# A change to a kernel

A Trainium2 kernel in raw Bass. Each change is traced through the code before it is run; then its result is given, and at the end why.

## The inputs

The reference program's inputs, by name, type and shape:

~~~text
x: float32 [32, 128, 128]
ctx_1024: float32 [32, 128, 128]
mask_BxS2_fk1: float32 [32, 128]
L0_xattn_Wq: float32 [128, 128]
L0_xattn_bq: float32 [128]
L0_xattn_Wk: float32 [128, 128]
L0_xattn_bk: float32 [128]
L0_xattn_Wv: float32 [128, 128]
L0_xattn_bv: float32 [128]
L0_xattn_Wo: float32 [128, 128]
L0_xattn_bo: float32 [128]
L0_ffn_gate_w: float32 [32, 128]
L0_ffn_w1: float32 [32, 128, 96]
L0_ffn_w3: float32 [32, 128, 96]
L0_ffn_w2: float32 [32, 96, 128]
L0_ffn_e_bias: float32 [32]
L1_xattn_Wq: float32 [128, 1024]
L1_xattn_Wk: float32 [128, 1024]
L1_xattn_Wv: float32 [128, 1024]
L1_xattn_Wo: float32 [1024, 128]
L1_ffn_gate_w: float32 [128, 8]
L1_ffn_w1: float32 [8, 128, 64]
L1_ffn_w3: float32 [8, 128, 64]
L1_ffn_w2: float32 [8, 64, 128]
L1_ffn_ws1: float32 [128, 128]
L1_ffn_ws3: float32 [128, 128]
L1_ffn_ws2: float32 [128, 128]
~~~

## The kernel

This version passes the check below. Parts that the changes do not touch are left out, as marked.

~~~python
import concourse.bass as bass
from concourse import mybir
from contextlib import ExitStack
import math
import numpy as np
F32 = mybir.dt.float32
F32R = mybir.dt.float32r
F16 = mybir.dt.float16
I32 = mybir.dt.int32
U32 = mybir.dt.uint32
ACT = mybir.ActivationFunctionType
ALU = mybir.AluOpType
AX = mybir.AxisListType
B, S, D = 32, 128, 128
P = 128
H = 16
D0, D1 = D // H, 64
GB = 4
G = B // GB
EPS = 1e-5
E0, I0, K0 = 32, 96, 4
E1, I1, K1, HS = 8, 64, 2, 128
TINY = 1e-37
LIFT = 64.0
LN_LIFT = math.log(LIFT)
NONE = -1e30
# ... lines 27 to 29 left out
NPR = 3
NB0 = 3
SPREADS = 13
def fill_of(s):
    g, at = divmod(s + FILL0, 8)
    if at < 5 and 0 <= g < G:
        return g, at
    return None
def fills_before(s):
    return sum(1 for t in range(-FILL0, s) if fill_of(t))
def attention0(nc, mem, psum, x_all, ctx_all, const, w, dram):
    NP = 2 * B
    FIRST, LAST = -FILL0, NP + 5
    scale = float(np.float32(1.0) / np.sqrt(np.float32(D0)))
    lifted = LN_LIFT / scale
    def sb(name, shape, dt=F32):
        return mem.enter_context(nc.sbuf_tensor(f"{name}_a0", shape, dt))
    def sem(name):
        return mem.enter_context(nc.semaphore(f"{name}_a0"))
# ... lines 49 to 63 left out
    T_BANK, M_BANK, PV, F_BANK = psum[:, 0:4, :], psum[:, 4:6, :], psum[:, 6, :], psum[:, 7, :]
    ATT_T, OUT = PV[:, 144:272], PV[:, 272:400]
# ... lines 66 to 73 left out
    with nc.Block() as block:
        @block.sync
        def _(sp):
            def spill_queries(g):
                sp.wait_ge(s_lo, 5 * g + 3)
                if g >= 2:
                    sp.wait_ge(s_spread, SPREADS * 16 * (g - 1))
                sp.dma_start(narrow_q[g % 2], q_hl[:, :, :]).then_inc(s_spill_q, 16)
            def spill_keys(g):
                sp.wait_ge(s_lo, 5 * g + 4)
                sp.dma_start(narrow_k[g % 2], k_hl[:, :, :]).then_inc(s_spill_k, 16)
            def spread_queries(g):
                if g and g < NB0:
                    sp.wait_ge(s_clear, g + 1)
                sp.wait_ge(s_spill_q, 16 * g + 16)
                if g >= NB0:
                    sp.wait_ge(s_sc, 8 * (g - NB0) + 8)
                halves = narrow_q[g % 2].rearrange("(r i d) l n -> i (d l) r n", r=4, i=4)
                for i in range(4):
                    for t in range(2):
                        sp.dma_start(q_pad[32 * i + t:32 * i + 32:2, g % NB0, :, i, :], halves[i]).then_inc(s_spread, 16)
                others = q_pad[3:4, g % NB0, :, 1:4, :].rearrange("o r i n -> o r (i n)")
                sp.dma_start(others, nothing[:, :].unsqueeze(1).broadcast_to([1, 4, 1536])).then_inc(s_spread, 16)
            def spread_keys(g):
                sp.wait_ge(s_spill_k, 16 * g + 16)
                halves = narrow_k[g % 2].rearrange("(r p) l n -> l p r n", p=32)
                for t in range(4):
                    skip = int(t == 3)
                    sp.dma_start(k_x[t + 4 * skip::4, g % NB0, :, :], halves[t % 2, skip:32]).then_inc(s_spread, 16)
# ... lines 103 to 117 left out
            def scores(s):
                b, j = divmod(s, 2)
                tok = slice(b % GB * P, (b % GB + 1) * P)
                par = b // GB % NB0
                pe.wait_ge(s_row[b % 4], 16 * (b // 4 + 1))
                if s >= 2:
                    pe.wait_ge(s_exp_hi, s - 1)
                for r in (2 * j, 2 * j + 1):
                    last_ = nc.tensor.matmul(T_BANK[:, 2 * (s % 2) + r % 2, :], k_x[:, par, r, tok], q_pad[:, par, r, :, tok],
                                             start=True, stop=True)
                last_.then_inc(s_sc, 1)
# ... lines 129 to 143 left out
            def transpose_maxima(b, s):
                pe.wait_ge(s_max, 2 * b + 2)
                if b:
                    pe.wait_ge(s_nmt, b)
                if n := fills_before(s):
                    pe.wait_ge(s_lo, n)
                nc.tensor.transpose(F_BANK[0:H, 0:P], negmax[:, b % 2, :], ident[:]).then_inc(s_nmt_mm, 1)
# ... lines 151 to 168 left out
            def transpose_att(b):
                pe.wait_ge(s_att, b + 1)
                nc.tensor.transpose(ATT_T, att[:, :], ident[:]).then_inc(s_att_mm, 1)
            def project(b):
                pe.wait_ge(s_att_t, b + 1)
                nc.tensor.matmul(OUT, att_t[:, :], w["wo"][:, :], start=True, stop=False)
                nc.tensor.matmul(OUT, const["ones"][:, :], w["bo"][:, :], start=False, stop=True).then_inc(s_out, 1)
# ... lines 176 to 276 left out
            def statistics(g, t):
                if g == 1 and t == 0:
                    dve.wait_ge(const["s_rest"], 32)
                if g and t == 0:
                    dve.wait_ge(s_mv, g)
                last_ = nc.vector.bn_stats(stats[:, t, :], x_all[:, (g * GB + t) * D:(g * GB + t + 1) * D])
                if t == GB - 1:
                    last_.then_inc(s_stats, 1)
            def aggregate(g):
                dve.wait_ge(s_stats, g + 1)
                if g:
                    dve.wait_ge(s_xhat, g)
                for t in range(GB):
                    last_ = nc.vector.bn_aggr(meanvar[:, t, :], stats[:, t, :])
                last_.then_inc(s_mv, 1)
# ... lines 292 to 309 left out
            def maxima(s):
                b, j = divmod(s, 2)
                dve.wait_ge(s_mm, s + 1)
                if j == 0 and b >= 2:
                    dve.wait_ge(s_nmt_mm, b - 1)
                nc.vector.tensor_reduce(negmax[:, b % 2, 8 * j:8 * j + 8], M_BANK.rearrange("p r (i k) -> p (r i) k", k=P),
                                        AX.X, ALU.max, negate=True).then_inc(s_max, 1)
            def normalise(b):
                dve.wait_ge(s_pv, 2 * b + 2)
                o = PV[:, 0:H * (D0 + 1)].rearrange("p (h d) -> p h d", d=D0 + 1)
                nc.vector.reciprocal(rden[:, :], o[:, :, D0]).then_inc(s_rden, 1)
                dve.wait_ge(s_rden, b + 1)
                if b:
                    dve.wait_ge(s_att_mm, b)
                nc.vector.tensor_tensor(att[:, :].rearrange("p (h d) -> p h d", d=D0), o[:, :, 0:D0],
                                        rden[:, :].unsqueeze(2).broadcast_to([P, H, D0]),
                                        ALU.mult).then_inc(s_att, 1)
            def add(b):
                dve.wait_ge(s_out, b + 1)
                x_b = x_all[:, b * D:(b + 1) * D]
                nc.vector.tensor_tensor(x_b, OUT, x_b, ALU.add).then_inc(s_x, 1)
# ... lines 331 to 360 left out
        @block.gpsimd
        def _(pool):
            def deviation(g):
                pool.wait_ge(s_mv, g + 1)
                nc.gpsimd.tensor_tensor(vareps[:, :], meanvar[:, :, 1], const["eps"][:, :].broadcast_to([P, GB]),
                                        ALU.add).then_inc(s_rstd, 1)
                pool.wait_ge(s_rstd, 2 * g + 1)
                nc.gpsimd.tensor_tensor(rstd[:, :], vareps[:, :], const["power"][:, :].broadcast_to([P, GB]),
                                        ALU.pow).then_inc(s_rstd, 1)
            def normal(g, t):
                pool.wait_ge(s_rstd, 2 * g + 2)
                if g:
                    pool.wait_ge(s_fill, 5 * (g - 1) + 1)
                last_ = nc.gpsimd.tensor_scalar(xhat[:, t, :], x_all[:, (g * GB + t) * D:(g * GB + t + 1) * D],
                                                meanvar[:, t, 0:1], rstd[:, t:t + 1], ALU.subtract, ALU.mult)
                if t == GB - 1:
                    last_.then_inc(s_xhat, 1)
# ... lines 378 to 380 left out
            for s in range(FIRST, LAST):
# ... lines 382 to 390 left out
                if 0 <= s < NP:
                    pool.wait_ge(s_exp_hi, s + 1)
                    nc.gpsimd.tensor_tensor(p_lo[:, s % RING0, :], probs[:, s % NPR, :], p_hi[:, s % RING0, :],
                                            ALU.subtract).then_inc(s_plo, 1)
# ... lines 395 to 401 left out
    def fills(group, names):
        return [(n[0], (group, int(n[1:] or 0))) for n in names.split()] if 0 <= group < G else []
# ... lines 404 to 426 left out
def combined1(s):
    g, at = divmod(s + 21, 8)
    b = g * GB + at // 2 - 1
    return b if at % 2 == 1 and GB <= b < B else None
def places1(first, last):
    place, n = {}, 0
    for s in range(first, last):
        for part in work1(s):
            for item in part:
                place[item] = (n % RING1, n // RING1)
                n += 1
    return place
def attention1(nc, mem, psum, x_all, const, w, rows_y, chosen, kept, gate, y, comb_t):
    NP = 2 * B
    FIRST, LAST = -18, NP + 10
    HD = D1
    scale = float(np.float32(1.0) / np.sqrt(np.float32(HD)))
    place = places1(FIRST, LAST)
    def sb(name, shape, dt=F32):
        return mem.enter_context(nc.sbuf_tensor(f"{name}_a1", shape, dt))
    def sem(name):
        return mem.enter_context(nc.semaphore(f"{name}_a1"))
# ... lines 449 to 462 left out
    T_BANK, M_BANK, PV = psum[:, 0:2, :], psum[:, 2:4, :], psum[:, 4:6, 0:4 * (HD + 1)]
    SHARED = [psum[:, 6 + n, :] for n in range(RING1)]
# ... lines 465 to 478 left out
    def lane(part, i):
        return slice(part * 512 + i * P, part * 512 + (i + 1) * P)
    with nc.Block() as block:
        @block.sync
        def _(sp):
            for g in range(G):
                if g >= 2:
                    sp.wait_ge(s_sc, 8 * (g - 2) + 8)
                for n in range(2):
                    for part, k_half in enumerate((k_a, k_b)):
                        sp.dma_start(k_half[:, g % 2, 4 * n:4 * n + 4, :], keys[g, n, :, part]).then_inc(s_keys[g % 2], 16)
                if g >= 2:
                    sp.wait_ge(s_pv, 8 * (g - 2) + 8)
                for n in range(2):
                    sp.dma_start(v_x[:, g % 2, 2 * n:2 * n + 2, :, :], vals[g, n]).then_inc(s_vals[g % 2], 16)
        @block.tensor
        def _(pe):
            def await_free(item):
                bank, n = place[item]
                pe.wait_ge(s_free[bank], n + 1)
# ... lines 499 to 517 left out
            def maxima(s):
# ... lines 519 to 525 left out
                for i in range(4):
                    for part in range(2):
                        rows = slice(64 * part, 64 * part + 64)
                        last_ = nc.tensor.matmul(M_BANK[:, part, i * P:(i + 1) * P], q_a[rows, par, 4 * j + i, tok],
                                                 k_a[rows, par, 4 * j + i, tok], start=True, stop=True)
                last_.then_inc(s_mm, 1)
            def values(s):
# ... lines 533 to 609 left out
            def exponentials(s):
                act.wait_ge(s_sc, s + 1)
                if s >= 3:
                    act.wait_ge(s_pv, s - 2)
                pair = T_BANK.rearrange("p a n -> p (a n)")
                nc.scalar.activation(probs[:, s % 3, :], pair, ACT.Exp, scale=scale).then_inc(s_exp, 1)
# ... lines 616 to 659 left out
        def _(dve):
            def combine(b):
                dve.wait_ge(s_fetch[b % NF1], 64 * (b // NF1 + 1))
                x_b = x_all[:, b * D:(b + 1) * D]
                for k in range(K0):
                    if k:
                        dve.wait_ge(s_add, 3 * b + k)
                    last_ = nc.vector.scalar_tensor_tensor(x_b, fetched[:, b % NF1, k, :], chosen["share"][:, b, k:k + 1], x_b,
                                                           ALU.mult, ALU.add)
                    last_.then_inc(s_add if k < K0 - 1 else s_whole, 1)
            def statistics(g):
                dve.wait_ge(s_whole, GB * g + GB)
                for t in range(GB):
                    last_ = nc.vector.bn_stats(stats[:, t, :], x_all[:, (g * GB + t) * D:(g * GB + t + 1) * D])
                last_.then_inc(s_stats, 1)
                dve.wait_ge(s_stats, g + 1)
                if g:
                    dve.wait_ge(s_xhat, g)
                for t in range(GB):
                    last_ = nc.vector.bn_aggr(meanvar[:, t, :], stats[:, t, :])
                last_.then_inc(s_mv, 1)
# ... lines 681 to 704 left out
            def maxima(s):
                b, j = divmod(s, 2)
                dve.wait_ge(s_mm, s + 1)
                if j == 0 and b >= 2:
                    bank, n = place[("nmt", b - 2)]
                    dve.wait_ge(s_full[bank], n + 1)
                out = negmax[:, b % 2, :].rearrange("p (a c) -> p a c", c=64)[:, :, 4 * j:4 * j + 4]
                nc.vector.tensor_reduce(out, M_BANK.rearrange("p a (i k) -> p a i k", k=P), AX.X, ALU.max,
                                        negate=True).then_inc(s_max, 1)
            def attention_out(s):
                b, j = divmod(s, 2)
                dve.wait_ge(s_pv, s + 1)
                o = PV.rearrange("p n (i d) -> p n i d", d=HD + 1)
                nc.vector.tensor_scalar(den[:, :, :], o[:, :, :, HD], TINY, None, ALU.max).then_inc(s_den, 1)
                dve.wait_ge(s_den, s + 1)
                nc.vector.reciprocal(rden[:, :, :], den[:, :, :]).then_inc(s_rden, 1)
# ... lines 721 to 728 left out
            def after(instruction):
                done[0] += 1
                instruction.then_inc(s_choice, 1)
                dve.wait_ge(s_choice, done[0])
            def statistics2(g):
                bank, n = place[("out", GB * g + GB - 1)]
                dve.wait_ge(s_free[bank], n + 1)
                if g:
                    dve.wait_ge(s_xhat2, g)
                for t in range(GB):
                    last_ = nc.vector.bn_stats(stats2[:, t, :], x_all[:, (g * GB + t) * D:(g * GB + t + 1) * D])
                last_.then_inc(s_stats2, 1)
                dve.wait_ge(s_stats2, g + 1)
                for t in range(GB):
                    last_ = nc.vector.bn_aggr(meanvar2[:, t, :], stats2[:, t, :])
                last_.then_inc(s_mv2, 1)
# ... lines 745 to 757 left out
            def share(g):
                after(nc.vector.scalar_tensor_tensor(earned[:, :, :], marked[:, :, 0:E1], 1.5 * NONE, biased[:, :, 0:E1],
                                                     ALU.is_lt, ALU.mult))
                after(nc.vector.tensor_reduce(total[:, :], earned[:, :, :], AX.X, ALU.add))
                after(nc.vector.reciprocal(total[:, :], total[:, :]))
                if g:
                    bank, n = place[("m", g - 1)]
                    dve.wait_ge(s_full[bank], n + 1)
                for half in range(2):
                    last_ = nc.vector.tensor_tensor(comb[:, :, half, 0:E1], earned[:, :, :],
                                                    total[:, :].unsqueeze(2).broadcast_to([P, GB, E1]), ALU.mult)
                last_.then_inc(s_comb, 1)
# ... lines 770 to 780 left out
            for s in range(FIRST, LAST):
# ... lines 782 to 790 left out
                b = combined1(s)
                if b is not None:
                    combine(b)
                if s % 8 == 4 and 1 <= (s + 12) // 8 < G:
# ... lines 795 to 801 left out
        @block.gpsimd
        def _(pool):
            def normal(g):
                pool.wait_ge(s_mv, g + 1)
                nc.gpsimd.tensor_tensor(vareps[:, :], meanvar[:, :, 1], const["eps"][:, :].broadcast_to([P, GB]),
                                        ALU.add).then_inc(s_var, 1)
                pool.wait_ge(s_var, g + 1)
                nc.gpsimd.tensor_tensor(invdev[:, :], vareps[:, :], const["power"][:, :].broadcast_to([P, GB]),
                                        ALU.pow).then_inc(s_rstd, 1)
                pool.wait_ge(s_rstd, 2 * g + 1)
                nc.gpsimd.tensor_tensor(rstd[:, :], invdev[:, :], mask[:, g * GB:(g + 1) * GB],
                                        ALU.mult).then_inc(s_rstd, 1)
                pool.wait_ge(s_rstd, 2 * g + 2)
                if g:
                    bank, n = place[("x", (g - 1, 0))]
                    pool.wait_ge(s_full[bank], n + 1)
                for t in range(GB):
                    last_ = nc.gpsimd.tensor_scalar(xhat[:, t, :], x_all[:, (g * GB + t) * D:(g * GB + t + 1) * D],
                                                    meanvar[:, t, 0:1], rstd[:, t:t + 1], ALU.subtract, ALU.mult)
                last_.then_inc(s_xhat, 1)
            def fetch(b, k):
                if b >= NF1 and k == 0:
                    pool.wait_ge(s_whole, b - NF1 + 1)
                nc.gpsimd.indirect_dma_start(fetched[:, b % NF1, k, :], None, rows_y,
                                             bass.IndirectOffsetOnAxis(ap=chosen["row"][:, b, k:k + 1],
                                                                       axis=0)).then_inc(s_fetch[b % NF1], 16)
            def normal2(g):
                pool.wait_ge(s_mv2, g + 1)
                nc.gpsimd.tensor_tensor(vareps2[:, :], meanvar2[:, :, 1], const["eps"][:, :].broadcast_to([P, GB]),
                                        ALU.add).then_inc(s_rstd2, 1)
                pool.wait_ge(s_rstd2, 2 * g + 1)
                nc.gpsimd.tensor_tensor(rstd2[:, :], vareps2[:, :], const["power"][:, :].broadcast_to([P, GB]),
                                        ALU.pow).then_inc(s_rstd2, 1)
                pool.wait_ge(s_rstd2, 2 * g + 2)
                if g:
                    bank, n = place[("y", g - 1)]
                    pool.wait_ge(s_full[bank], n + 1)
                for t in range(GB):
                    last_ = nc.gpsimd.tensor_scalar(xhat2[:, t, :], x_all[:, (g * GB + t) * D:(g * GB + t + 1) * D],
                                                    meanvar2[:, t, 0:1], rstd2[:, t:t + 1], ALU.subtract, ALU.mult)
                last_.then_inc(s_xhat2, 1)
            for b in range(GB + 1):
                for k in range(K0):
                    fetch(b, k)
            normal(0)
            for s in range(FIRST, LAST):
                g, at = divmod(s + 21, 8)
                if 1 <= g < G:
                    for k in (0, 1) if at % 2 == 0 else (2, 3):
                        if g * GB + at // 2 > GB:
                            if k % 2 == 0 and 0 <= s - 1 < NP:
                                pool.wait_ge(s_max, min(s + LM1, NP))
                            elif 0 <= s - 1 < NP:
                                pool.wait_ge(s_att, s)
                            fetch(g * GB + at // 2, k)
                if s % 8 == 5 and 1 <= (s + 11) // 8 < G:
# ... lines 858 to 860 left out
def plain_view(t):
    return t.bitcast(F32) if t.dtype == F32R else t
def layer0_weights(nc, mem, bank, const, w, raw, s_raw):
    s_mm, s_hi, s_lo = (mem.enter_context(nc.semaphore(n)) for n in ("turned", "split_hi", "split_lo"))
    with nc.Block() as block:
        split = [("wq", P), ("wk", P), ("wv", P), ("gate", E0)]
        @block.tensor
        def _(pe):
            pe.wait_ge(s_raw, 16 * 10)
            for n, (name, rows) in enumerate(split + [("wo", P)]):
                nc.tensor.transpose(bank[n][:, 0:rows], raw[name], const["ident"][0:rows, 0:rows]).then_inc(s_mm, 1)
            pe.wait_ge(s_hi, 5)
            nc.tensor.matmul(bank[5][0:1, 0:D], raw["bv"], w["wo"][:, :], start=True, stop=True).then_inc(s_mm, 1)
        @block.scalar
        def _(act):
            for n, (name, width) in enumerate(split):
                act.wait_ge(s_mm, n + 1)
                nc.scalar.activation(w[name][0][:, :], bank[n][:, 0:width], ACT.Copy).then_inc(s_hi, 1)
            act.wait_ge(s_mm, 5)
            nc.scalar.activation(w["wo"][:, :], bank[4][:, 0:P], ACT.Copy).then_inc(s_hi, 1)
        @block.vector
        def _(dve):
            for n, (name, width) in enumerate(split):
                dve.wait_ge(s_hi, n + 1)
                nc.vector.tensor_tensor(w[name][1][:, :], bank[n][:, 0:width], plain_view(w[name][0][:, :]),
                                        ALU.subtract).then_inc(s_lo, 1)
            dve.wait_ge(s_mm, 6)
            nc.vector.tensor_tensor(w["bo"][0:1, :], bank[5][0:1, 0:D], raw["bo"], ALU.add)
TILE = 256
STRIDE = B * S + TILE
TILES = B * S * K0 // TILE + E0
PAIRS = TILES // 2
REC = 4 * I0 + 2 * D
def experts0(nc, mem, psum, x_all, ctx_all, const, w, a, dram, chosen, later, kept, last):
    rows_x, rows_y = dram
    keys, vals = kept
    ident = const["ident"]
    def sb(name, shape, dt=F32):
        return mem.enter_context(nc.sbuf_tensor(f"{name}_x0", shape, dt))
    def sem(name):
        return mem.enter_context(nc.semaphore(f"{name}_x0"))
    def half_rows(listed_rows):
        return listed_rows.rearrange("(j p) c -> p j c", p=P)
    record = sb("record", [P, E0, REC], F16)
    W1_HI, W1_LO, W3_HI, W3_LO = (slice(n * I0, (n + 1) * I0) for n in range(4))
    W2_HI, W2_LO = (slice(4 * I0 + n * D, 4 * I0 + (n + 1) * D) for n in range(2))
    ident16 = sb("ident16", [P, P], F16)
    base_x, base_w = sb("base_x", [1, TILES], I32), sb("base_w", [1, TILES], I32)
    s_scatter, s_zero, s_late = [sem("scatter0"), sem("scatter1")], sem("zero"), sem("late")
    with ExitStack() as routing:
        def rt(name, shape, dt=F32):
            return routing.enter_context(nc.sbuf_tensor(f"{name}_r0", shape, dt))
        def rsem(name):
            return routing.enter_context(nc.semaphore(f"{name}_r0"))
        raw_even, raw3 = rt("raw_even", [P, E0 * D]), rt("raw3", [P, E0, I0])
        raw1 = raw_even[:, 0:E0 * I0].rearrange("p (e i) -> p e i", i=I0)
        raw2 = raw_even[0:I0, :].rearrange("p (e d) -> p e d", d=D)
        table = rt("table", [P, 256 + 2 * TILES])
        EBASE, STEP, COUNT, FIRST_ROW = table[:, 192:224], table[0:E0, 224:256], table[0:E0, 256:256 + TILES], table[0:1, 256 + TILES:]
        half = rt("half", [P, 192], F16)
        ABOVE, UP_TO, BELOW = half[:, 0:128], half[0:E0, 128:160], half[0:E0, 160:192]
        ones16, zeros = rt("ones16", [P, P], F16), rt("zeros", [P, 2, 2 * D], F16)
        ebias = rt("ebias", [P, E0])
        stats, meanvar = rt("stats", [P, GB, 6]), rt("meanvar", [P, 2, GB, 2])
        vareps, rstd = rt("vareps", [P, 2, GB]), rt("rstd", [P, 2, GB])
        xhat = rt("xhat", [P, GB, D])
        rows = rt("rows", [P, 2, GB, 2, D], F16)
        turned = rt("turned", [P, 2, GB, 2, P], F16)
        score, biased = rt("score", [P, 2, GB, E0]), rt("biased", [P, GB, E0 + 4])
# ... lines 930 to 933 left out
        placed, slot = rt("placed", [P, GB, E0]), rt("slot", [P, B, E0])
        slots, index = rt("slots", [P, GB, 8]), rt("index", [P, B, K0], U32)
        same = rt("same", [P, GB, K0, E0])
        pad_row = rt("pad_row", [1, E0], I32)
        count_col, longer, tiles_col = rt("count_col", [E0, 1]), rt("longer", [E0, E0]), rt("tiles_col", [E0, 1])
# ... lines 939 to 948 left out
        XT = [psum[:, n, :].bitcast(F16) for n in range(2)]
        LG, RK = ([psum[:, n, 0:GB * E0], psum[:, n, 256:256 + GB * E0]] for n in (2, 3))
        CNT, ROW = psum[:, 4, 0:128], psum[:, 4, 128:512]
        KV = [psum[:, 5 + n, :] for n in range(3)]
# ... lines 953 to 965 left out
        FINE = 9
        def zero_pads(engine, first):
            engine.wait_ge(s_listed, 1)
            bases = [engine.alloc_register(f"pad{first}_{n}") for n in range(4)]
            for e in range(4 * first, E0, 8):
                engine.reg_load(bases, pad_row[0:1, e:e + 4])
                for base in bases:
                    at = engine.snap(base, min_val=0, max_val=E0 * STRIDE - TILE)
                    engine.dma_start(half_rows(rows_x[bass.ds(at, TILE), :]), zeros[:, :, :]).then_inc(s_zero, 16)
        with nc.Block() as block:
            @block.sync
            def _(sp):
                def store_values(g, n):
                    sp.wait_ge(s_v, 8 * g + 4 * n + 4)
                    sp.dma_start(vals[g, n], v_out[:, n, :, :, :]).then_inc(s_v_out[n], 16)
                def store_keys(g, n):
                    sp.wait_ge(s_kv_lo, FINE * g + 1 + 4 * n + 4)
                    sp.dma_start(keys[g, n], k_out[:, n, :, :, :]).then_inc(s_k_out[n], 16)
# ... lines 984 to 1007 left out
            def _(pe):
# ... lines 1009 to 1041 left out
                def logits(g):
# ... lines 1043 to 1045 left out
                    for t in range(GB):
                        for h in range(2):
                            n = 2 * t + h
                            last_ = nc.tensor.transpose(XT[g % 2][:, n * P:(n + 1) * P], rows[:, g % 2, t, h, :], ident16[:])
                    last_.then_inc(s_turn, 1)
                    pe.wait_ge(s_turned, g + 1)
# ... lines 1052 to 1076 left out
                    ranks(g)
                    keep(g, 4, 13)
                    if g + 1 < G:
                        logits(g + 1)
                    keep(g, 13, 17)
                pe.wait_ge(s_sum, 2 * G)
                nc.tensor.matmul(CNT[0:E0, 0:1], so_far[:, G, :], ones16[:, 0:1], start=True, stop=True)
                nc.tensor.matmul(CNT[0:1, 32:32 + E0], ones16[:, 0:1], so_far[:, G, :], start=True, stop=True).then_inc(s_counted, 1)
                pe.wait_ge(s_listed, 2)
                nc.tensor.matmul(CNT[0:E0, 64:65], UP_TO, tiles16[:, 0:1], start=True, stop=True)
                nc.tensor.matmul(CNT[:, 96:96 + E0], tiles16[:, :], BELOW, start=True, stop=True).then_inc(s_counted, 1)
                pe.wait_ge(s_listed, 3)
                nc.tensor.matmul(ROW[0:1, 0:TILES], ones16[0:E0, 0:1], passed[:, :], start=True, stop=True)
                nc.tensor.matmul(ROW[0:1, 256:256 + TILES], tiles16[:, 0:1], passed[:, :], start=True,
                                 stop=True).then_inc(s_counted, 1)
            @block.scalar
            def _(act):
                def split(n, views):
                    src, hi, _ = views
                    act.wait_ge(s_raw[n], 16)
                    nc.scalar.activation(hi, src, ACT.Copy).then_inc(s_split, 1)
                def masked(g):
                    for t in range(GB):
                        b = g * GB + t
                        c = ctx_all[:, b * D:(b + 1) * D]
                        last_ = nc.scalar.activation(c, c, ACT.Copy, scale=const["mask"][:, b:b + 1])
                    last_.then_inc(s_masked, 1)
                def upper_rows(g):
                    act.wait_ge(s_xhat, g + 1)
                    if g >= 2:
                        act.wait_ge(s_scatter[g % 2], 256 * (g // 2))
                        act.wait_ge(s_turn, g - 1)
                    nc.scalar.activation(rows[:, g % 2, :, 0, :], xhat[:, :, :], ACT.Copy).then_inc(s_hi, 1)
                def grades(g):
                    act.wait_ge(s_turn, g + 1)
                    if g >= 2:
                        act.wait_ge(s_logit, g - 1)
                    nc.scalar.activation(turned[:, g % 2, :, :, :].rearrange("p t h n -> p (t h n)"), XT[g % 2][:, :],
                                         ACT.Copy).then_inc(s_turned, 1)
                    act.wait_ge(s_logit, g + 1)
                    nc.scalar.activation(score[:, g % 2, :, :], LG[g % 2].rearrange("p (t e) -> p t e", e=E0),
                                         ACT.Sigmoid).then_inc(s_score, 1)
                def keep(g, first, last):
                    for at in range(first, last):
                        kind, n = made[at]
                        o = KV[(len(made) * g + at) % 3]
                        act.wait_ge(s_kv, len(made) * g + at + 1)
                        if kind == "c":
                            nc.scalar.activation(c_hi[:, :], o, ACT.Copy).then_inc(s_kv_hi, 1)
                        elif kind == "v":
                            t, half_ = divmod(n, 2)
                            b = g * GB + t
                            if g and n % 4 == 0:
                                act.wait_ge(s_v_out[n // 4], 16 * g)
                            if half_ == 0:
                                nc.scalar.activation(v_out[:, t // 2, t % 2, :, D1], const["unit"][:, :], ACT.Copy,
                                                     scale=const["mask"][:, b:b + 1])
                            nc.scalar.activation(v_out[:, t // 2, t % 2, half_ * 8:half_ * 8 + 8, 0:D1],
                                                 o.rearrange("p (h d) -> p h d", d=D1), ACT.Copy,
                                                 scale=const["mask"][:, b:b + 1]).then_inc(s_v, 1)
                        else:
# ... lines 1138 to 1166 left out
            def _(dve):
                done = [0]
                def after(instruction):
                    done[0] += 1
                    instruction.then_inc(s_c, 1)
                    dve.wait_ge(s_c, done[0])
# ... lines 1173 to 1185 left out
                def normal(g):
                    dve.wait_ge(s_rstd, 2 * g + 2)
                    if g:
                        dve.wait_ge(s_lo, g)
                    for t in range(GB):
                        n = g * GB + t
                        last_ = nc.vector.tensor_scalar(xhat[:, t, :], x_all[:, n * D:(n + 1) * D], meanvar[:, g % 2, t, 0:1],
                                                        rstd[:, g % 2, t:t + 1], ALU.subtract, ALU.mult)
                    last_.then_inc(s_xhat, 1)
                def lower_rows(g):
                    dve.wait_ge(s_hi, g + 1)
                    nc.vector.tensor_tensor(rows[:, g % 2, :, 1, :], xhat[:, :, :], rows[:, g % 2, :, 0, :],
                                            ALU.subtract).then_inc(s_lo, 1)
                def choose(g):
# ... lines 1200 to 1205 left out
                    after(last_)
                    after(nc.vector.tensor_copy(top[:, :, 0:K0], top8[:, :, 0:K0]))
                    for t in range(GB):
                        last_ = nc.vector.match_replace(marked[:, t, :], top[:, t, :], biased[:, t, :], 2.0 * NONE)
# ... lines 1210 to 1234 left out
                    after(last_)
                    nc.vector.tensor_single_scalar(index[:, g * GB:(g + 1) * GB, :], slots[:, :, 0:K0], -1.0,
                                                   ALU.add).then_inc(s_index, 1)
                    wide = [P, GB, K0, E0]
                    after(nc.vector.tensor_tensor(same[:, :, :, :], at.unsqueeze(2).broadcast_to(wide),
                                                  slots[:, :, 0:K0].unsqueeze(3).broadcast_to(wide), ALU.is_equal))
                    after(nc.vector.tensor_tensor(same[:, :, :, :], same[:, :, :, :],
                                                  comb[:, :, :].unsqueeze(2).broadcast_to(wide), ALU.mult))
                    after(nc.vector.tensor_reduce(chosen["share"][:, g * GB:(g + 1) * GB, :], same[:, :, :, :], AX.X, ALU.add))
                def split(n, views):
                    src, hi, lo = views
                    dve.wait_ge(s_split, n + 1)
                    nc.vector.tensor_tensor(lo, src, hi, ALU.subtract).then_inc(s_parted, 1)
                def lower(g, first, last):
                    for at in range(first, last):
                        kind, n = made[at]
                        o = KV[(len(made) * g + at) % 3]
                        dve.wait_ge(s_kv_hi, FINE * g + (1 if kind == "c" else 2 + n))
                        hi, lo = (c_hi[:, :], c_lo[:, :]) if kind == "c" else (k_out[:, n // 4, 0, n % 4, :], k_out[:, n // 4, 1, n % 4, :])
                        nc.vector.tensor_tensor(lo, o, hi, ALU.subtract).then_inc(s_kv_lo, 1)
                nc.vector.memset(biased[:, :, E0:E0 + 4], NONE)
                nc.vector.memset(top[:, :, K0:8], NONE)
                nc.vector.memset(so_far[:, 0, :], 0.0).then_inc(s_set, 1)
                statistics(0)
# ... lines 1259 to 1283 left out
                after(nc.vector.tensor_copy(count_col[:, :], CNT[0:E0, 0:1]))
                after(nc.vector.tensor_scalar(longer[:, :], STEP, count_col[:, :], None, ALU.is_lt))
                after(nc.vector.tensor_reduce(tiles_col[:, :], longer[:, :], AX.X, ALU.add))
                nc.vector.tensor_copy(tiles16[:, :], tiles_col[:, :].broadcast_to([E0, P])).then_inc(s_listed, 1)
                dve.wait_ge(s_counted, 2)
                after(nc.vector.tensor_copy(ends_col[:, :], CNT[0:E0, 64:65]))
                nc.vector.tensor_scalar(passed[:, :], COUNT, ends_col[:, :], None, ALU.is_ge).then_inc(s_listed, 1)
                dve.wait_ge(s_counted, 3)
                after(nc.vector.scalar_tensor_tensor(row_a[:, :], ROW[0:1, 256:256 + TILES], -float(TILE), FIRST_ROW, ALU.mult, ALU.add))
# ... lines 1293 to 1295 left out
                dve.wait_ge(s_parted, 5)
                after(nc.vector.scalar_tensor_tensor(shift[:, :], EBASE, -1.0, CNT[:, 96:96 + E0], ALU.mult, ALU.add))
                after(nc.vector.tensor_tensor(packed[:, :, :], slot[:, :, :], shift[:, :].unsqueeze(1).broadcast_to([P, B, E0]),
                                              ALU.add))
                after(nc.vector.scalar_tensor_tensor(packed[:, :, :], slot[:, :, :], 0.0, packed[:, :, :], ALU.is_gt, ALU.mult))
                for b in range(B):
                    last_ = nc.vector.max(packed8[:, b, :], packed[:, b, :])
                after(last_)
                nc.vector.tensor_copy(chosen["row"][:, :, :], packed8[:, :, 0:K0])
            @block.gpsimd
            def _(pool):
                def reciprocal_deviation(g):
                    pool.wait_ge(s_mv, g + 1)
                    if g >= 2:
                        pool.wait_ge(s_xhat, g - 1)
                    nc.gpsimd.tensor_tensor(vareps[:, g % 2, :], meanvar[:, g % 2, :, 1],
                                            const["eps"][:, :].broadcast_to([P, GB]), ALU.add).then_inc(s_rstd, 1)
                    pool.wait_ge(s_rstd, 2 * g + 1)
                    nc.gpsimd.tensor_tensor(rstd[:, g % 2, :], vareps[:, g % 2, :],
                                            const["power"][:, :].broadcast_to([P, GB]), ALU.pow).then_inc(s_rstd, 1)
                nc.gpsimd.memset(ones16[:, :], 1.0)
                nc.gpsimd.memset(zeros[:, :, :], 0.0).then_inc(s_set, 1)
                reciprocal_deviation(0)
                for g in range(G):
                    if g + 1 < G:
                        reciprocal_deviation(g + 1)
                    pool.wait_ge(s_index, g + 1)
                    pool.wait_ge(s_lo, g + 1)
                    for t in range(GB):
                        for k in range(K0):
                            nc.gpsimd.indirect_dma_start(
                                rows_x, bass.IndirectOffsetOnAxis(ap=index[:, g * GB + t, k:k + 1], axis=0),
                                rows[:, g % 2, t, :, :].rearrange("p h d -> p (h d)"), None).then_inc(s_scatter[g % 2], 16)
    LAG = 2
    with ExitStack() as tiles:
        def tl(name, shape, dt=F32):
            return tiles.enter_context(nc.sbuf_tensor(f"{name}_t0", shape, dt))
        def tsem(name):
            return tiles.enter_context(nc.semaphore(f"{name}_t0"))
        listed = tl("listed", [P, 4, 2, 2, 2 * D], F16)
        turned = tl("turned", [P, 2, 2, 2, TILE], F16)
        gate, hidden = tl("gate", [I0, 2, 512]), tl("hidden", [I0, 2, 512])
        h_hi, h_lo = tl("h_hi", [I0, 3, 512], F16), tl("h_lo", [I0, 3, 512], F16)
        result = tl("result", [P, 2, 4, D])
        raw_last, raw_gate, raw_pick = tl("raw_last", [P, 3, NF]), tl("raw_gate", [P, E1]), tl("raw_pick", [P, CHUNKS, P])
        s_last, s_last_hi = tsem("last"), tsem("last_hi")
        uppers = [(raw_last[:, n, :], last[name][0][:, :]) for n, name in enumerate(("w1", "w3", "w2"))]
        uppers += [(raw_gate[:, :], last["gate"][0][:, :]), (raw_pick[:, :, :], last["pick"][:, :, :])]
        lowers = [last[name][1][:, :] for name in ("w1", "w3", "w2", "gate")]
        s_turn, s_turned, s_gate, s_up, s_silu, s_hid, s_hh, s_hl, s_down, s_result = (
            tsem(n) for n in ("turn", "turned", "gate", "up", "silu", "hid", "h_hi", "h_lo", "down", "result"))
        s_listed, s_store = [tsem(f"listed{n}") for n in range(4)], [tsem(f"store{n}") for n in range(2)]
        XT = [psum[:, n, :].bitcast(F16) for n in range(2)]
        GT, UP, Y = ([psum[:, n + m, :] for m in range(2)] for n in (2, 4, 6))
        with nc.Block() as block:
            @block.sync
            def _(sp):
                sp.wait_ge(s_zero, 16 * (E0 + 1))
                routed = E1 * I1
                for n, name in ((0, "1"), (1, "3")):
                    sp.dma_start(raw_last[:, n, 0:routed].rearrange("p (e i) -> p e i", i=I1),
                                 a["L1_ffn_w" + name].rearrange("e h i -> h e i")).then_inc(s_last, 16)
                    sp.dma_start(raw_last[:, n, routed:NF], a["L1_ffn_ws" + name]).then_inc(s_last, 16)
# ... lines 1359 to 1362 left out
                sp.dma_start(raw_pick[:, :, :], a["c_pick1"]).then_inc(s_last, 16)
                sp.wait_ge(s_scatter[0], 256 * (G // 2))
                sp.wait_ge(s_scatter[1], 256 * (G // 2))
                bases = [sp.alloc_register(f"rows{i}") for i in range(2)]
                for q in range(PAIRS):
                    sp.reg_load(bases, base_x[0:1, 2 * q:2 * q + 2])
# ... lines 1369 to 1380 left out
                def turn(q):
                    pe.wait_ge(s_listed[q % 4], 32 * (q // 4 + 1))
                    if q >= 2:
                        pe.wait_ge(s_turned, q - 1)
                    for i in range(2):
                        for h in range(2):
                            for j in range(2):
                                n = (2 * i + h) * 2 + j
                                last_ = nc.tensor.transpose(XT[q % 2][:, n * P:(n + 1) * P],
                                                            listed[:, q % 4, i, j, h * D:(h + 1) * D], ident16[:])
                    last_.then_inc(s_turn, 1)
# ... lines 1392 to 1434 left out
                def finish(q):
                    act.wait_ge(s_down, q + 1)
                    if q >= 2:
                        act.wait_ge(s_store[q % 2], 16 * (q // 2))
                    nc.scalar.activation(result[:, q % 2, :, :].rearrange("p i d -> p (i d)"), Y[q % 2][:, :],
                                         ACT.Copy).then_inc(s_result, 1)
                    act.wait_ge(s_result, q + 1)
                    act.dma_start(rows_y[q * 512:(q + 1) * 512, :].rearrange("(i p) d -> p i d", p=P),
                                  result[:, q % 2, :, :]).then_inc(s_store[q % 2], 16)
# ... lines 1444 to 1462 left out
                def copy(q):
                    dve.wait_ge(s_turn, q + 1)
                    if q >= 2:
                        dve.wait_ge(s_up, q - 1)
                    nc.vector.tensor_copy(turned[:, q % 2, :, :, :].rearrange("p i h n -> p (i h n)"),
                                          XT[q % 2][:, :]).then_inc(s_turned, 1)
# ... lines 1469 to 1482 left out
            @block.gpsimd
            def _(pool):
                for q in range(PAIRS):
                    pool.wait_ge(s_hh, q + 1)
                    if q >= 3:
                        pool.wait_ge(s_down, q - 2)
                    nc.gpsimd.tensor_tensor(h_lo[:, q % 3, :], hidden[:, q % 2, :], h_hi[:, q % 3, :],
                                            ALU.subtract).then_inc(s_hl, 1)
NF = E1 * I1 + HS
CHUNKS = NF // P
WRING = 5
def ffn1(nc, mem, bank, x_all, w, y, comb_t, out):
    def sb(name, shape, dt=F32):
        return mem.enter_context(nc.sbuf_tensor(f"{name}_f1", shape, dt))
    def sem(name):
        return mem.enter_context(nc.semaphore(f"{name}_f1"))
# ... lines 1499 to 1504 left out
    GATE, UP, CB, YB = [bank[0], bank[1]], [bank[2], bank[3]], [bank[4], bank[5]], [bank[6], bank[7]]
    ROUTED = CHUNKS - 1
    units = [(g, k) for g in range(G) for k in range(CHUNKS)]
    def shares(n):
        return n // CHUNKS * ROUTED + min(n % CHUNKS, ROUTED)
    with nc.Block() as block:
# ... lines 1511 to 1550 left out
            def upper(n):
                g, k = units[n]
                if n >= WRING:
                    act.wait_ge(s_y, n - WRING + 1)
                if k < ROUTED:
                    act.wait_ge(s_a, shares(n) + 1)
                    src = weighted[:, n % 3, :]
                else:
                    act.wait_ge(s_hid, n + 1)
                    src = hidden[:, n % 3, :]
                nc.scalar.activation(w_hi[:, n % WRING, :], src, ACT.Copy).then_inc(s_wh, 1)
# ... lines 1562 to 1570 left out
        def _(dve):
            def add(g):
                dve.wait_ge(s_y, CHUNKS * g + CHUNKS)
                rows = x_all[:, g * 512:(g + 1) * 512]
                nc.vector.tensor_tensor(rows, YB[g % 2], rows, ALU.add).then_inc(s_x, 1)
            for n, (g, k) in enumerate(units):
                dve.wait_ge(s_silu, n + 1)
# ... lines 1578 to 1589 left out
        @block.gpsimd
        def _(pool):
            for n, (g, k) in enumerate(units):
                pool.wait_ge(s_wh, n + 1)
                src = weighted if k < ROUTED else hidden
                nc.gpsimd.tensor_tensor(w_lo[:, n % WRING, :], src[:, n % 3, :], w_hi[:, n % WRING, :],
                                        ALU.subtract).then_inc(s_wl, 1)
        @block.sync
        def _(sp):
            for g in range(G):
                sp.wait_ge(s_x, g + 1)
                sp.dma_start(out[:, g * GB:(g + 1) * GB, :],
                             x_all[:, g * GB * D:(g + 1) * GB * D].rearrange("p (b d) -> p b d", d=D)).then_inc(s_store, 16)
            sp.wait_ge(s_store, 16 * G)
def program(nc, a, out, spill, lists, kept):
    with ExitStack() as mem:
        def sb(name, shape, dt=F32):
            return mem.enter_context(nc.sbuf_tensor(name, shape, dt))
        psum = mem.enter_context(nc.psum_tensor("psum", [P, 8, 512], F32))
# ... lines 1609 to 1616 left out
        gate0 = sb("gate0_hi", [P, E0], F16), sb("gate0_lo", [P, E0], F16)
        chosen = {"row": sb("chosen_row", [P, B, K0], U32), "share": sb("chosen_share", [P, B, K0])}
        s_in, s_mk = (mem.enter_context(nc.semaphore(n)) for n in ("inputs", "mask_tr"))
        bo0 = sb("bo0", [P, D])
        const["s_power"] = mem.enter_context(nc.semaphore("power_set"))
        maskt = sb("mask_rows", [B, P])
        const["s_rest"] = mem.enter_context(nc.semaphore("inputs_rest"))
        s_raw = mem.enter_context(nc.semaphore("raw_in"))
        bias0 = sb("bias0", [P, 2])
        first = ExitStack()
        raw0 = {n: first.enter_context(nc.sbuf_tensor(f"raw_{n}", s, F32))[:, :]
                for n, s in (("wq", [P, P]), ("wk", [P, P]), ("wv", [P, P]), ("wo", [P, P]), ("gate", [E0, P]), ("bv", [P, 1]),
                             ("bo", [1, D]))}
        with nc.Block() as block:
            @block.sync
            def _(sp):
                def rows(t, first, last):
                    return t[:, first * D:last * D].rearrange("p (b d) -> p b d", d=D)
                x_rows, ctx_rows = a["x"].rearrange("b s d -> s b d"), a["ctx_1024"].rearrange("b s d -> s b d")
                sp.dma_start(rows(x_all, 0, GB), x_rows[:, 0:GB, :]).then_inc(s_in, 16)
                for dst, src in ((const["ident"][:, :], a["c_ident"]), (raw0["wq"], a["L0_xattn_Wq"]),
                                 (raw0["wk"], a["L0_xattn_Wk"]), (raw0["wv"], a["L0_xattn_Wv"]),
# ... lines 1639 to 1641 left out
                    sp.dma_start(dst, src).then_inc(s_raw, 16)
                for dst, src in ((rows(ctx_all, 0, GB), ctx_rows[:, 0:GB, :]), (maskt[:, :], a["mask_BxS2_fk1"]),
                                 (const["low_comb1"][:, :], a["c_low_comb1"])):
                    sp.dma_start(dst, src).then_inc(s_in, 16)
                sp.dma_start(rows(x_all, GB, B), x_rows[:, GB:B, :]).then_inc(const["s_rest"], 16)
                sp.dma_start(rows(ctx_all, GB, B), ctx_rows[:, GB:B, :]).then_inc(const["s_rest"], 16)
            @block.tensor
            def _(pe):
                pe.wait_ge(s_raw, 16 * 10)
                pe.wait_ge(s_in, 16 * 4)
                nc.tensor.transpose(bank[0][:, 0:B], maskt[:, :], const["ident"][0:B, 0:B]).then_inc(s_mk, 1)
            @block.vector
            def _(dve):
                nc.vector.memset(const["eps"][:, :], EPS)
                nc.vector.memset(const["unit"][:, :], 1.0)
                nc.vector.memset(const["ones"][:, :], 0.0).then_inc(const["s_power"], 1)
                nc.vector.memset(bo0[:, :], 0.0)
                dve.wait_ge(const["s_power"], 1)
                nc.vector.memset(const["ones"][0:1, :], 1.0)
                nc.vector.memset(const["power"][:, :], -0.5).then_inc(const["s_power"], 1)
                dve.wait_ge(s_mk, 1)
                nc.vector.tensor_copy(const["mask"][:, :], bank[0][:, 0:B])
        with ExitStack() as scope:
            def sc(name, shape, dt=F32):
                return scope.enter_context(nc.sbuf_tensor(name, shape, dt))
# ... lines 1667 to 1671 left out
        def at(name, shape, dt=F16):
            return mem.enter_context(nc.sbuf_tensor(name, shape, dt))
# ... lines 1674 to 1676 left out
        later = {"wq": tuple(attending.enter_context(nc.sbuf_tensor(f"wq1_{n}", [P, H * D1], F16)) for n in ("hi", "lo")),
                 "wo": attending.enter_context(nc.sbuf_tensor("wo1", [P, H * D1 // P, D], F32)),
                 "sel": attending.enter_context(nc.sbuf_tensor("sel1", [P, 8, P], F16))}
        with ExitStack() as scope:
            experts0(nc, scope, psum, x_all, ctx_all, const, {"gate": gate0}, a, lists, chosen, later, kept, last)
        comb_t = attending.enter_context(nc.sbuf_tensor("comb_t", [P, B * S], F16))
# ... lines 1683 to 1689 left out
def constants():
    f = np.float32
    ident = np.eye(P, dtype=f)
    rows = np.arange(P)
    sel1 = np.zeros((P, 8, P), f)
    for m in range(8):
        sel1[rows % 64 == m, m, :] = 1
    pick1 = np.zeros((P, (E1 * I1 + HS) // P, P), f)
    for n in range(E1 * I1 + HS):
# ... lines 1699 to 1713 left out
def kernel(**inputs):
# ... lines 1715 to 1719 left out
    args = {n: nc.dram_tensor(n, v.shape, F32, kind="ExternalInput").ap() for n, v in arrays.items()}
    out = nc.dram_tensor("out", (B, S, D), F32, kind="ExternalOutput").ap()
    spill = (nc.dram_tensor("narrow_q", (2, P, 2, 512), F16, kind="Internal").ap(),
             nc.dram_tensor("narrow_k", (2, P, 2, 512), F16, kind="Internal").ap())
    kept = (nc.dram_tensor("keys1", (G, 2, P, 2, 4, 512), F16, kind="Internal").ap(),
            nc.dram_tensor("values1", (G, 2, P, 2, H, D1 + 1), F32, kind="Internal").ap())
    lists = (nc.dram_tensor("rows_x", (E0 * STRIDE + TILE, 2 * D), F16, kind="Internal").ap(),
             nc.dram_tensor("rows_y", (TILES * TILE, D), F32, kind="Internal").ap())
# ... lines 1728 to 1731 left out
~~~

## The check

Each version is built for the chip and then run in the instruction-level simulator with its race detector on. The run must end, and the outputs must be finite and agree with the reference within bounds. A version can fail by a data race, a semaphore race, a deadlock, NaN or inf, wrong values, a read of memory that it has not written, or a refusal by the build. The simulator fills memory that was never written with NaN and refuses most reads of bytes that still belong to an earlier tile. The race detector takes semaphore waits and drains, with what follows from them, as order. Queue order serves between TensorE's matmuls and transposes, except in the row-tile case below; on another engine it does not order a compute instruction's write after an earlier compute instruction's read, whatever the distance. It also counts as data races, when nothing orders them, two engines on one PSUM bank and 32-partition quadrant, reads included; two matmuls from different row tiles of one tiling mode into one bank and quadrant; and two Pool instructions in which different Q7 cores both read or both write the same 16 partitions, the cores being counted from each operand's start partition. A wait on an engine's compute instruction covers its earlier compute instructions. Most reads of SBUF or PSUM bytes last written under another tensor's name are refused, padding included.

## Change 1, to the kernel above

~~~diff
--- before.py
+++ after.py
@@ -1104,7 +1104,8 @@
                 def upper_rows(g):
                     act.wait_ge(s_xhat, g + 1)
                     if g >= 2:
-                        act.wait_ge(s_scatter[g % 2], 256 * (g // 2))
+                        for n in range(2):
+                            act.wait_ge(s_scatter[n], 8 * 16 * (g - 1))
                         act.wait_ge(s_turn, g - 1)
                     nc.scalar.activation(rows[:, g % 2, :, 0, :], xhat[:, :, :], ACT.Copy).then_inc(s_hi, 1)
                 def grades(g):
@@ -1323,9 +1324,12 @@
                     pool.wait_ge(s_lo, g + 1)
                     for t in range(GB):
                         for k in range(K0):
+                            n = (g * GB + t) * K0 + k
+                            if n >= 2:
+                                pool.wait_ge(s_scatter[n % 2], 16 * (n // 2))
                             nc.gpsimd.indirect_dma_start(
                                 rows_x, bass.IndirectOffsetOnAxis(ap=index[:, g * GB + t, k:k + 1], axis=0),
-                                rows[:, g % 2, t, :, :].rearrange("p h d -> p (h d)"), None).then_inc(s_scatter[g % 2], 16)
+                                rows[:, g % 2, t, :, :].rearrange("p h d -> p (h d)"), None).then_inc(s_scatter[n % 2], 16)
     LAG = 2
     with ExitStack() as tiles:
         def tl(name, shape, dt=F32):
~~~

### Trace

1. The hunks.
 - Hunk 1, `upper_rows(g)` on ScalarE for g >= 2: the wait on `s_scatter[g % 2]` for `256 * (g // 2)` becomes waits on both semaphores for `8 * 16 * (g - 1)`. It protects the fp16 buffer `rows[:, g % 2, :, 0, :]`.
 - Hunk 2, the Pool scatter loop: a flat number `n = (g * GB + t) * K0 + k`; from n = 2 on a wait `s_scatter[n % 2] >= 16 * (n // 2)`; the increment moves from `s_scatter[g % 2]` to `s_scatter[n % 2]`. Operands are the same.

2. Count of increments. With GB = 4 and K0 = 4, each group issues 16 scatters, and G = 8 gives n = 0..127. Group g holds n = 16g..16g+15, eight even and eight odd. Each group therefore adds 8 * 16 = 128 to each semaphore, and the final value is 64 * 16 = 1024 on both. The next block's `sp.wait_ge(s_scatter[0], 256 * (G // 2))` and its twin ask for 1024. The totals agree, and neither wait is too low or unreachable.

3. Can a Pool wait be off by one? n = 2 waits for `s_scatter[0] >= 16`, supplied by n = 0. n = 3 waits for `s_scatter[1] >= 16`, supplied by n = 1. n = 64 waits for `s_scatter[0] >= 512`, from the 32 scatters 0, 2, ..., 62. n = 127 waits for `s_scatter[1] >= 1008`, from the 63 odd scatters below it. Each threshold is exactly the sum of all earlier scatters on that semaphore, so scatter n is issued only when its semaphore has none in flight.

4. Can different increments meet one wait? The Trainium skill's DMA page warns that two DMAs in flight on one semaphore can fill each other's count, since up to 16 engines post +1 each. Here `if n >= 2: pool.wait_ge(s_scatter[n % 2], 16 * (n // 2))` leaves one DMA per semaphore. At any multiple of 16 the set of finished scatters is unique. No clear of either semaphore is printed. The new intermediate thresholds used on ScalarE would be unsafe without this line; with it they are exact.

5. Does hunk 1 cover the right reads? `upper_rows(g)` overwrites the slot read by group g-2's scatters, whose last is n = 16(g-1) - 1. For g = 2, both semaphores must reach 128: scatters 0..15, all of group 0. Scatter 16 can only add to `s_scatter[0]` after its own wait for 128, so it cannot stand in for scatter 14. For g = 5, the value 512 covers n = 0..63, groups 0..3. For g = 7, 768 covers n = 0..95, groups 0..5. Group g-2 is complete each time. `act.wait_ge(s_turn, g - 1)` stays after the loop and still covers TensorE's reads.

6. The lower half `rows[:, g % 2, :, 1, :]` is written by VectorE in `lower_rows`, which has no scatter wait of its own. It has `dve.wait_ge(s_hi, g + 1)`, raised by the ScalarE activation that follows both scatter waits. The order carries through.

7. Does Pool now wait for something that waits for Pool? Each new wait is on scatters already issued, needing no further instruction. `reciprocal_deviation(g + 1)` still precedes group g's scatters, so `s_rstd` comes as before, only later in time. `upper_rows(2)` needs group 0 complete; group 0 needs `s_index >= 1` and `s_lo >= 1`, neither dependent on group 2. For g = 7, it needs groups up to 5, whose scatters need their own index and rows, the scatters before them and the Pool work ahead of them in its queue (up to `reciprocal_deviation(6)`), none of it from group 7. No cycle arises.

8. Neighbouring memory. Scatter n used to be unordered with all others of its group; now it follows n-2, so ordering among writes to `rows_x` only grows. The final scatters still read `rows` and `index` near the scope exit; the new waits remove no ordering there. `sp` keeps its two waits for 1024 before the register loads and list reading that follow.

9. Names and legality. `n` is local in `upper_rows` and in the Pool function; printed Pool code has no other use of it there. The added instructions are plain semaphore waits on their own engines. No buffer, dtype or shape is new. ScalarE, sync and other parts left out could name `s_scatter` too; nothing is assumed about them.

10. Weighing. Totals, partial thresholds and slot reuse all agree. The riskiest access is ScalarE's overwrite of `rows[:, g % 2, :, 0, :]` against group g-2's scatters. It is closed by the two waits for `8 * 16 * (g - 1)`, made exact by the one-in-flight wait on Pool. The cost is slower scatter issue, not wrong data. The forecast is a pass.

Verdict before the run: it passes the check (chance of passing: 95 in 100).

### Result

The version passed the check. It also gave the right result on a Trainium2 chip.

## Why change 1 passed

A near version failed with a semaphore race:

~~~text
SemaphoreRace: Pool (I-7305) waits for semaphore $139 scatter0_x0 >= 16, which can be met by Pool (I-7299) (incremented it to 16) and also by Pool (I-7302) (incremented it to 32): on hardware the wait may pass after either.
~~~

From that version to this one:

~~~diff
--- before.py
+++ after.py
@@ -892,5 +892,4 @@
 PAIRS = TILES // 2
 REC = 4 * I0 + 2 * D
-UNDERWAY = 2
 def experts0(nc, mem, psum, x_all, ctx_all, const, w, a, dram, chosen, later, kept, last):
     rows_x, rows_y = dram
@@ -1106,5 +1105,6 @@
                     act.wait_ge(s_xhat, g + 1)
                     if g >= 2:
-                        act.wait_ge(s_scatter[g % 2], 256 * (g // 2))
+                        for n in range(2):
+                            act.wait_ge(s_scatter[n], 8 * 16 * (g - 1))
                         act.wait_ge(s_turn, g - 1)
                     nc.scalar.activation(rows[:, g % 2, :, 0, :], xhat[:, :, :], ACT.Copy).then_inc(s_hi, 1)
@@ -1325,9 +1325,10 @@
                     for t in range(GB):
                         for k in range(K0):
-                            if t * K0 + k >= UNDERWAY:
-                                pool.wait_ge(s_scatter[g % 2], 256 * (g // 2) + 16 * (t * K0 + k - UNDERWAY + 1))
+                            n = (g * GB + t) * K0 + k
+                            if n >= 2:
+                                pool.wait_ge(s_scatter[n % 2], 16 * (n // 2))
                             nc.gpsimd.indirect_dma_start(
                                 rows_x, bass.IndirectOffsetOnAxis(ap=index[:, g * GB + t, k:k + 1], axis=0),
-                                rows[:, g % 2, t, :, :].rearrange("p h d -> p (h d)"), None).then_inc(s_scatter[g % 2], 16)
+                                rows[:, g % 2, t, :, :].rearrange("p h d -> p (h d)"), None).then_inc(s_scatter[n % 2], 16)
     LAG = 2
     with ExitStack() as tiles:
~~~

The easiest place to break was Pool keeping two scatters in flight while waiting for one of them. The near version did this with every scatter of a group on `s_scatter[g % 2]`. With `UNDERWAY = 2`, its third scatter in group 0 waited for 256 * 0 + 16 * (2 - 2 + 1) = 16, while scatters 0 and 1 were both free to raise `scatter0`. That matches the message: I-7305 waits for 16, and either I-7299 or I-7302 can meet it (likely scatters 0 and 1).

This version alternates `s_scatter[n % 2]` and waits `pool.wait_ge(s_scatter[n % 2], 16 * (n // 2))` before issue. Scatter 2 waits for 16 on semaphore 0, which only scatter 0 has raised; scatter 1 raises the other. Each semaphore has at most one scatter in flight, so every multiple of 16 names one finished set.

`upper_rows` was changed to match: both semaphores at `8 * 16 * (g - 1)` mean groups 0 to g-2 are done. Scatter 16(g-1) cannot fill in early, because it first waits for that same value.

The rule comes from the message and from the Trainium skill's DMA page: two in-flight DMAs sharing a semaphore can fill each other's count, so each in-flight slot needs its own where a wait counts only some of the DMAs in flight.

The trace in hindsight. The forecast was right. Step 4 decided it: one scatter in flight per semaphore, kept by the new Pool wait. Steps 2, 3 and 5 recount correctly: 128 per group on each semaphore and 1024 at the end; 512 at n = 64 and 1008 at n = 127; 128, 512 and 768 at g = 2, 5 and 7.

Step 7's claim that `s_index` for group 0 does not depend on group 2 rests on `choose`, partly left out. The pass settles that doubt for the simulator, and the chip run gave the right result. Step 9 left open uses of `s_scatter` in unprinted lines; the simulator reported no race from them.

To carry over. When DMAs are throttled to N in flight by waits that count only some of those in flight, check that each in-flight slot has its own semaphore, so that a partial threshold names one finished set. Then recount every other wait on those semaphores against the new distribution.
